# A change to a kernel

A Trainium2 kernel in raw Bass. Each change is traced through the code before it is run; then its result is given, and at the end why.

## The inputs

From the reference program:

~~~python
kernel_name = 'mk_cond_resid_d2_seqx_r2_6278c0'
_drawn_inputs = setup_inputs
def setup_inputs(seed: int=0):
    np.random.seed(seed)
    _w = jnp.asarray
    def _rec_inputs():
        import jax
        import jax.numpy as jnp
        _rk = jax.random.key(seed)
        x = -7.109e-05 + 0.9999 * jax.random.normal(jax.random.fold_in(_rk, 1), (32, 128, 2048), jnp.float32)
        _lenS = 128 - jax.random.randint(jax.random.fold_in(_rk, 7), (32,), 0, max(1, 128 // 4) + 1, jnp.int32)
        _lenS2 = 128 - jax.random.randint(jax.random.fold_in(_rk, 8), (32,), 0, max(1, 128 // 4) + 1, jnp.int32)
        itok_B_0_15 = jax.random.randint(jax.random.fold_in(_rk, 11), (32,), 0, 16, jnp.int32)
        itok_B_3_7 = jax.random.randint(jax.random.fold_in(_rk, 12), (32,), 3, 8, jnp.int32)
        return (x, itok_B_0_15, itok_B_3_7)
    x, itok_B_0_15, itok_B_3_7 = _rec_inputs()
    def _L0_cond_setup():
        import jax, jax.numpy as jnp
        import numpy as np
        B, C, T = (64, 128, 2048)
        S, D = (16, 128)
        key = jax.random.key(seed)
        k1, k2, k3 = jax.random.split(key, 3)
        x = jax.random.normal(k1, (B, C, T), dtype=jnp.float32)
        condition = jax.random.randint(k2, (B,), 0, S, dtype=jnp.int64)
        bound = float(np.sqrt(6.0 / C))
        weights = jax.random.uniform(k3, (S, C, D), dtype=jnp.float32, minval=-bound, maxval=bound)
        return {'x': x, 'condition': condition, 'weights': weights}
    _L0_cond_all = _L0_cond_setup()
    _L0_cond_in = {k: v for k, v in _L0_cond_all.items() if k in ('weights',)}
    del _L0_cond_all
    def _L1_cond_setup():
        import jax, jax.numpy as jnp
        import numpy as np
        MAX_LORAS, OUT, IN = (8, 2048, 2048)
        B, S = (4, 1024)
        key = jax.random.key(seed)
        k1, k2, k3 = jax.random.split(key, 3)
        x = jax.random.normal(k1, (B, S, IN), dtype=jnp.float32)
        weight = jax.random.normal(k2, (MAX_LORAS, OUT, IN), dtype=jnp.float32) * 0.02
        adapter_ids = jax.random.randint(k3, (B,), 0, MAX_LORAS, dtype=jnp.int32)
        return {'x': x, 'weight': weight, 'adapter_ids': adapter_ids}
    _L1_cond_all = _L1_cond_setup()
    _L1_cond_in = {k: v for k, v in _L1_cond_all.items() if k in ('weight',)}
    del _L1_cond_all
    return {'x': x, 'itok_B_0_15': itok_B_0_15, 'itok_B_3_7': itok_B_3_7, 'L0_cond_weights': _L0_cond_in['weights'], 'L1_cond_weight': _L1_cond_in['weight']}
def setup_inputs(seed=0):
    import zlib
    import numpy as np
    out = dict(_drawn_inputs(seed))
    spreads = {}
    factors = {}
    for name, (base, spread) in spreads.items():
        noise = np.random.default_rng([zlib.crc32(name.encode()), seed]).standard_normal(out[name].shape)
        drawn = base * np.exp(spread * noise) if base else spread * noise
        out[name] = jnp.asarray(drawn.astype(out[name].dtype))
    for name, factor in factors.items():
        out[name] = (out[name] * factor).astype(out[name].dtype)
    return out
~~~

## The kernel

This version passes the check below.

~~~python
from contextlib import ExitStack
import concourse.bass as bass
from concourse import mybir
F32 = mybir.dt.float32
F32R = mybir.dt.float32r
I32 = mybir.dt.int32
ALU = mybir.AluOpType
COPY = mybir.ActivationFunctionType.Copy
AX_X = mybir.AxisListType.X
ds = bass.ds
P = 128
B = 32
T = 2048
NC = 512
CHUNKS = T // NC
STEPS = CHUNKS * B
KB = T // P
SQ = 32
QUAD = P // SQ
PIECES = 4
KP = KB // PIECES
PF = SQ * KP
XF = T // QUAD
OA = NC // SQ
WBUF = KB * NC
HALF = KP * NC // 2
RAMP = 4
AHEAD = 2
UP, DOWN = (0, 1), (2, 3)
XQ = T // PIECES
EXPERTS = 8
MAXQ = 32
DMA = 16
def build(nc, x, cond, adapter, w0, w1, out):
    ctx = ExitStack()
    with ctx:
        def sb(name, shape, dt=F32):
            return ctx.enter_context(nc.sbuf_tensor(name, shape, dt))
        def ps(name, shape):
            return ctx.enter_context(nc.psum_tensor(name, shape, F32))
        def sem(name):
            return ctx.enter_context(nc.semaphore(name))
        w_high = sb("w_high", [P, 2 * WBUF], F32R)
        w_low = sb("w_low", [P, 2 * WBUF], F32R)
        w_nat = [sb(f"w_nat{s}", [P, OA * PF]) for s in range(2)]
        w_turn = [sb(f"w_turn{s}", [P, KP * NC]) for s in range(2)]
        x_nat = sb("x_nat", [P, QUAD * XF])
        x_turn = sb("x_turn", [P, KB * P])
        x_high = [sb(f"x_high{s}", [P, KB * P], F32R) for s in range(2)]
        x_low = [sb(f"x_low{s}", [P, KB * P], F32R) for s in range(2)]
        z_raw = sb("z_raw", [P, NC])
        z_high = sb("z_high", [P, NC], F32R)
        z_low = sb("z_low", [P, NC], F32R)
        a_full = [sb(f"a_full{s}", [P, P]) for s in range(2)]
        a_high = sb("a_high", [P, P], F32R)
        a_low = sb("a_low", [P, P], F32R)
        out_sb = [sb(f"out_sb{s}", [P, NC]) for s in range(2)]
        ident = sb("ident", [P, P])
        chunk_seq, counting, key_row, not_before, at_step, own, before, before_group, hot = (
            x_turn[:, i * P:(i + 1) * P] for i in range(9))
        by_group = hot[:, 0:2 * MAXQ]
        grid = x_turn[:, 9 * P:9 * P + EXPERTS * B].rearrange("p (e b) -> p e b", b=B)
        has = x_turn[:, 11 * P:11 * P + EXPERTS * B].rearrange("p (e b) -> p e b", b=B)
        small = x_turn[:, 13 * P:15 * P]
        counts, score, expert_no = (small[:, i * EXPERTS:(i + 1) * EXPERTS] for i in range(3))
        from_last, other, place, in_first, order = (small[:, 32 + i * B:32 + (i + 1) * B] for i in range(5))
        lead = small[0:1, 32 + 5 * B:32 + 5 * B + 8]
        part_i = sb("part_i", [P, 1], I32)
        seq_i = sb("seq_i", [P, 1], I32)
        quad_i = sb("quad_i", [P, 1], I32)
        ids_row = sb("ids_row", [P, B], I32)
        cond_i = sb("cond_i", [P, 1], I32)
        expert_i = sb("expert_i", [P, 1], I32)
        best_i = sb("best_i", [P, 1], I32)
        first_e = sb("first_e", [P, 1], I32)
        cols = sb("cols", [P, 16])
        COLS = ["seq", "cond", "result", "group", "first_row", "first_eye", "one",
                "quad", "key", "group_key", "rank", "start", "first", "row", "next_group", "expert"]
        def col(first, last=None):
            return cols[:, COLS.index(first):COLS.index(last or first) + 1]
        SEQ, COND, RESULT, GROUP = range(4)
        step_tab = sb("step_tab", [4, STEPS + 2], I32)
        buffer_tab = sb("buffer_tab", [4, STEPS + 2], I32)
        ROW, EYE, FIRST = range(3)
        group_tab = sb("group_tab", [3, 2 * MAXQ + 2], I32)
        first_row_tab = sb("first_row_tab", [1, 1], I32)
        first_seq_tab = sb("first_seq_tab", [1, 8], I32)
        z_ps = [ps(f"z_ps{s}", [P, NC]) for s in range(RAMP)]
        out_ps = ps("out_ps", [P, NC])
        group_ps, group_tab_ps, step_ps = z_ps[1][:, 0:1], z_ps[1][0:3, P:P + 2 * MAXQ], z_ps[0][0:4, 0:STEPS]
        ids_loaded = sem("ids_loaded")
        own_loaded = sem("own_loaded")
        consts_made = sem("consts_made")
        sort_step = sem("sort_step")
        sort_mm = sem("sort_mm")
        first_known = sem("first_known")
        tables_made = sem("tables_made")
        w_loaded = [sem(f"w_loaded{s}") for s in range(2)]
        w_diag = sem("w_diag")
        w_half_turned = sem("w_half_turned")
        w_turned = sem("w_turned")
        w_rounded = sem("w_rounded")
        w_ready = sem("w_ready")
        xq_loaded = [sem(f"xq_loaded{s}") for s in range(RAMP)]
        xq_turned = sem("xq_turned")
        xq_high_made = sem("xq_high_made")
        xq_split = sem("xq_split")
        x_loaded = sem("x_loaded")
        x_turned = sem("x_turned")
        x_high_made = sem("x_high_made")
        x_split = sem("x_split")
        a_loaded = [sem(f"a_loaded{s}") for s in range(2)]
        a_ready = sem("a_ready")
        a_high_made = sem("a_high_made")
        a_split = sem("a_split")
        gemm_done = sem("gemm_done")
        z_copied = sem("z_copied")
        z_split = sem("z_split")
        out_made = sem("out_made")
        out_copied = sem("out_copied")
        out_stored = [sem(f"out_stored{s}") for s in range(2)]
        ramp_high = [x_high[0][:], x_high[1][:]] + [w_high[:, WBUF + s * T:WBUF + (s + 1) * T] for s in (2, 3)]
        ramp_low = [x_low[0][:], x_low[1][:]] + [w_low[:, WBUF + s * T:WBUF + (s + 1) * T] for s in (2, 3)]
        block = ctx.enter_context(nc.Block())
        def by_step(eng, row, t, most, tab=step_tab):
            return eng.value_load(tab[row:row + 1, ds(t, 1)], min_val=0, max_val=most)
        def of_group(eng, row, q, most, least=0):
            return eng.value_load(group_tab[row:row + 1, ds(q, 1)], min_val=least, max_val=most)
        def count_groups(eng):
            return by_step(eng, GROUP, STEPS - 1, MAXQ - 1) + 1
        def load_sequence(eng, b):
            for j in range(QUAD):
                eng.dma_start(x_nat[j * SQ:(j + 1) * SQ, :].rearrange("p (a f) -> p a f", a=QUAD),
                              x[ds(b, 1), :, j * XF:(j + 1) * XF].rearrange("o (a p) f -> p (o a) f", p=SQ))\
                    .then_inc(x_loaded, DMA)
        rows = w1.rearrange("e o i -> (e o) i")
        def first_row(eng):
            return eng.value_load(first_row_tab[:], min_val=0, max_val=rows.shape[0] - NC)
        def first_seq(eng, s):
            return eng.value_load(first_seq_tab[:, s:s + 1], min_val=0, max_val=B - 1)
        def load_piece(eng, m, row, quads):
            chunk = rows[ds(row, NC), :].rearrange("(a p) i -> p a i", p=SQ)
            for j in quads:
                i0 = j * XF + m * PF
                eng.dma_start(w_nat[m % 2][j * SQ:(j + 1) * SQ, :].rearrange("p (a f) -> p a f", f=PF),
                              chunk[:, :, i0:i0 + PF]).then_inc(w_loaded[m % 2], DMA)
        def load_x_quarter(eng, m, s, b, quads):
            for j in quads:
                i0 = j * XF + m * PF
                eng.dma_start(x_nat[j * SQ:(j + 1) * SQ, s * XQ:(s + 1) * XQ].rearrange("p (a f) -> p a f", a=QUAD),
                              x[ds(b, 1), :, i0:i0 + PF].rearrange("o (a p) f -> p (o a) f", p=SQ))\
                    .then_inc(xq_loaded[s], DMA)
        @block.sync
        def _(sp):
            sp.dma_start(ids_row[:], adapter.partition_broadcast(P)).then_inc(ids_loaded, DMA)
            sp.dma_start(cond_i[:], bass.AP(cond.tensor, 0, [[0, CHUNKS], [1, B], [1, 1]])).then_inc(own_loaded, DMA)
            sp.dma_start(expert_i[:], bass.AP(adapter.tensor, 0, [[0, CHUNKS], [1, B], [1, 1]])).then_inc(own_loaded, DMA)
            sp.wait_ge(first_known, 1)
            row0 = first_row(sp)
            load_piece(sp, 0, row0, UP)
            sp.wait_ge(first_known, 2)
            seqs = {}
            for s in (0, 2):
                seqs[s] = first_seq(sp, s)
                load_x_quarter(sp, 0, s, seqs[s], UP + DOWN)
            for m in range(1, PIECES):
                sp.wait_ge(w_turned, m + 1)
                load_piece(sp, m, row0, UP + DOWN)
                for s in (0, 2):
                    sp.wait_ge(xq_turned, (m - 1) * RAMP + s + 1)
                    load_x_quarter(sp, m, s, seqs[s], UP + DOWN)
            sp.wait_ge(tables_made, 2)
            row1 = of_group(sp, ROW, 1, rows.shape[0] - NC)
            for i in range(AHEAD):
                b = by_step(sp, SEQ, RAMP + i, B - 1)
                for m in range(PIECES):
                    if i == 0:
                        sp.wait_ge(xq_turned, (PIECES - 1) * RAMP + m + 1)
                    else:
                        sp.wait_ge(x_turned, 2 * (RAMP + i - 1) + m // 2 + 1)
                    load_x_quarter(sp, m, m, b, UP + DOWN)
                sp.wait_ge(w_turned, PIECES + i + 1)
                load_piece(sp, i, row1, UP + DOWN)
            for m in range(AHEAD, PIECES):
                sp.wait_ge(w_turned, PIECES + m + 1)
                load_piece(sp, m, row1, UP + DOWN)
            with sp.Fori(2, count_groups(sp)) as q:
                row = of_group(sp, ROW, q, rows.shape[0] - NC)
                for m in range(PIECES):
                    sp.wait_ge(w_turned, q * PIECES + m + 1)
                    load_piece(sp, m, row, UP + DOWN)
        @block.gpsimd
        def _(pool):
            pool.sem_inc(x_split, 2 * RAMP)
            nc.gpsimd.iota(grid, [[1, EXPERTS], [0, B]], channel_multiplier=0,
                           allow_small_or_imprecise_dtypes=True).then_inc(consts_made, 1)
            nc.gpsimd.iota(expert_no, [[1, EXPERTS]], channel_multiplier=0,
                           allow_small_or_imprecise_dtypes=True).then_inc(consts_made, 1)
            nc.gpsimd.iota(from_last, [[-1, B]], base=B, channel_multiplier=0,
                           allow_small_or_imprecise_dtypes=True).then_inc(consts_made, 1)
            nc.gpsimd.memset(ident[:], 0.0).then_inc(consts_made, 1)
            nc.gpsimd.iota(chunk_seq.rearrange("p (c b) -> p c b", b=B), [[512, CHUNKS], [1, B]], channel_multiplier=0,
                           allow_small_or_imprecise_dtypes=True).then_inc(consts_made, 1)
            nc.gpsimd.iota(counting, [[1, P]], channel_multiplier=0,
                           allow_small_or_imprecise_dtypes=True).then_inc(consts_made, 1)
            nc.gpsimd.iota(part_i[:], [[0, 1]], channel_multiplier=1).then_inc(consts_made, 1)
            pool.wait_ge(consts_made, 4)
            nc.gpsimd.affine_select(out=ident[:], in_=ident[:], compare_op=ALU.not_equal, fill=1.0, base=0,
                                    pattern=[[-1, P]], channel_multiplier=1).then_inc(consts_made, 1)
            pool.wait_ge(consts_made, CONSTS)
            def x_rest(t, s, halves=(0, 1)):
                for h in halves:
                    half = slice(h * T // 2, (h + 1) * T // 2)
                    pool.wait_ge(x_high_made, t * 2 + (h + 1))
                    nc.gpsimd.tensor_tensor(x_low[s][:, half], x_turn[:, half], x_high[s][:, half], ALU.subtract)\
                        .then_inc(x_split, 1)
            def z_rest(t):
                pool.wait_ge(z_copied, 2 * t + 2)
                nc.gpsimd.tensor_tensor(z_low[:], z_raw[:], z_high[:], ALU.subtract).then_inc(z_split, 1)
            def add_eye(s, loads):
                pool.wait_ge(a_loaded[s], loads * DMA)
                nc.gpsimd.tensor_tensor(a_full[s][:], a_full[s][:], ident[:], ALU.add).then_inc(a_ready, 1)
            def a_rest(t, s):
                pool.wait_ge(a_high_made, t + 1)
                nc.gpsimd.tensor_tensor(a_low[:], a_full[s][:], a_high[:], ALU.subtract).then_inc(a_split, 1)
            for m in range(PIECES):
                for s in range(RAMP):
                    part = slice(m * XQ, (m + 1) * XQ)
                    pool.wait_ge(xq_high_made, m * RAMP + s + 1)
                    nc.gpsimd.tensor_tensor(ramp_low[s][:, part], x_turn[:, s * XQ:(s + 1) * XQ], ramp_high[s][:, part],
                                            ALU.subtract).then_inc(xq_split, 1)
                if m == 0:
                    add_eye(0, 1)
                if m == 1:
                    a_rest(0, 0)
                    add_eye(1, 1)
            z_rest(0)
            x_rest(4, 0, (0,))
            a_rest(1, 1)
            z_rest(1)
            x_rest(4, 0, (1,))
            add_eye(0, 2)
            a_rest(2, 0)
            z_rest(2)
            add_eye(1, 2)
            a_rest(3, 1)
            z_rest(3)
            x_rest(5, 1)
            add_eye(0, 3)
            a_rest(4, 0)
            with pool.Fori(RAMP // 2, STEPS // 2 - 1) as p:
                for s in (1, 0):
                    t = 2 * p + (2 - s)
                    z_rest(t - 1)
                    x_rest(t + 1, 1 - s)
                    add_eye(s, p + (2 - s))
                    a_rest(t, s)
            z_rest(STEPS - 2)
            add_eye(1, STEPS // 2)
            a_rest(STEPS - 1, 1)
        @block.scalar
        def _(act):
            act.sem_inc(out_copied, 1)
            act.sem_inc(x_loaded, (RAMP + AHEAD) * QUAD * DMA)
            act.sem_inc(x_high_made, 2 * RAMP)
            def load_x(t):
                load_sequence(act, by_step(act, SEQ, t, B - 1))
            def load_a(t, s):
                c = by_step(act, COND, t, w0.shape[0] - 1)
                act.dma_start(a_full[s][:], w0[ds(c, 1), :, :].rearrange("o c d -> (o c) d"))\
                    .then_inc(a_loaded[s], DMA)
            def take_x(t, s):
                for h in range(2):
                    half = slice(h * T // 2, (h + 1) * T // 2)
                    act.wait_ge(x_turned, t * 2 + (h + 1))
                    nc.scalar.activation(x_high[s][:, half], x_turn[:, half], COPY).then_inc(x_high_made, 1)
            def take_z(t, s, raw=True):
                act.wait_ge(gemm_done, t + 2)
                if raw:
                    nc.scalar.activation(z_raw[:], z_ps[s][:], COPY).then_inc(z_copied, 1)
                nc.scalar.activation(z_high[:], z_ps[s][:], COPY).then_inc(z_copied, 1)
            def take_out(t, s, stored):
                at = by_step(act, RESULT, t, B * P * T - NC)
                if stored is not None:
                    act.wait_ge(out_stored[s], stored * DMA)
                act.wait_ge(out_made, t + 1)
                nc.scalar.activation(out_sb[s][:], out_ps[:], COPY).then_inc(out_copied, 1)
                act.wait_ge(out_copied, t + 2)
                act.dma_start(bass.AP(out.tensor, at, [[T, P], [1, NC]]), out_sb[s][:]).then_inc(out_stored[s], DMA)
            def take_a(t, s):
                act.wait_ge(a_ready, t + 1)
                nc.scalar.activation(a_high[:], a_full[s][:], COPY).then_inc(a_high_made, 1)
            def beside(t, s, stored, more=True):
                take_z(t - 1, 1 - s)
                if more:
                    take_x(t + 1, 1 - s)
                    load_x(t + 2)
                    act.wait_ge(a_split, t)
                    load_a(t + 1, 1 - s)
                take_out(t - 1, 1 - s, stored)
                take_a(t, s)
            act.wait_ge(consts_made, CONSTS)
            nc.scalar.activation(out_sb[0][:, 0:1], ident[:, 0:1], COPY)
            act.wait_ge(first_known, 1)
            load_piece(act, 0, first_row(act), DOWN)
            act.wait_ge(first_known, 2)
            seqs = {}
            for s in (1, 3):
                seqs[s] = first_seq(act, s)
                load_x_quarter(act, 0, s, seqs[s], DOWN + UP)
            def round_w(m, h):
                if h == 0:
                    act.wait_ge(w_half_turned, m + 1)
                else:
                    act.wait_ge(w_turned, m + 3)
                at = m * KP * NC + h * HALF
                nc.scalar.activation(w_high[:, at:at + HALF], w_turn[m % 2][:, h * HALF:(h + 1) * HALF], COPY)\
                    .then_inc(w_rounded, 1)
            def round_x_quarter(m, s):
                act.wait_ge(xq_turned, m * RAMP + s + 1)
                nc.scalar.activation(ramp_high[s][:, m * XQ:(m + 1) * XQ], x_turn[:, s * XQ:(s + 1) * XQ], COPY)\
                    .then_inc(xq_high_made, 1)
            for m in range(PIECES):
                round_w(m, 0)
                round_x_quarter(m, 0)
                round_w(m, 1)
                for s in range(1, RAMP):
                    round_x_quarter(m, s)
                    if s in seqs and m < PIECES - 1:
                        load_x_quarter(act, m + 1, s, seqs[s], DOWN + UP)
                if m == 0:
                    act.wait_ge(tables_made, 2)
                    load_a(0, 0)
                    load_a(1, 1)
                if m == 1:
                    take_a(0, 0)
                if m == 2:
                    act.wait_ge(a_split, 1)
                    load_a(2, 0)
            take_z(0, 0)
            take_x(4, 0)
            take_out(0, 0, None)
            take_a(1, 1)
            act.wait_ge(out_made, 1)
            take_z(1, 1)
            act.wait_ge(a_split, 2)
            load_a(3, 1)
            take_out(1, 1, None)
            take_a(2, 0)
            act.wait_ge(out_made, 2)
            take_z(2, 2)
            take_x(5, 1)
            load_x(6)
            act.wait_ge(a_split, 3)
            load_a(4, 0)
            take_out(2, 0, 1)
            take_a(3, 1)
            act.wait_ge(out_made, 3)
            take_z(3, 3)
            act.wait_ge(a_split, 4)
            load_a(5, 1)
            take_out(3, 1, 1)
            take_a(4, 0)
            with act.Fori(RAMP // 2, STEPS // 2 - 1) as p:
                beside(2 * p + 1, 1, p)
                beside(2 * p + 2, 0, p)
            beside(STEPS - 1, 1, STEPS // 2 - 1, more=False)
            take_z(STEPS - 1, 1, raw=False)
            take_out(STEPS - 1, 1, STEPS // 2 - 1)
            for s in range(2):
                act.wait_ge(out_stored[s], STEPS // 2 * DMA)
        @block.vector
        def _(dve):
            done = [0]
            def link(instruction):
                done[0] += 1
                instruction.then_inc(sort_step, 1)
                dve.wait_ge(sort_step, done[0])
            dve.sem_inc(w_turned, 2)
            dve.sem_inc(x_turned, 2 * RAMP)
            nc.vector.memset(cols[:], 0.0).then_inc(sort_step, 1)
            nc.vector.memset(step_tab[:], 0).then_inc(sort_step, 1)
            done[0] = 2
            dve.wait_ge(consts_made, CONSTS)
            nc.vector.tensor_scalar(seq_i[:], part_i[:], B - 1, None, ALU.bitwise_and).then_inc(sort_step, 1)
            nc.vector.tensor_scalar(quad_i[:], part_i[:], P - B, None, ALU.bitwise_and).then_inc(sort_step, 1)
            done[0] += 2
            dve.wait_ge(sort_step, done[0])
            nc.vector.tensor_copy(col("seq"), seq_i[:]).then_inc(sort_step, 1)
            nc.vector.tensor_copy(col("quad"), quad_i[:]).then_inc(sort_step, 1)
            nc.vector.tensor_scalar(col("result"), quad_i[:], float(NC // B), None, ALU.mult).then_inc(sort_step, 1)
            nc.vector.memset(col("one"), 1.0).then_inc(sort_step, 1)
            done[0] += 4
            dve.wait_ge(sort_step, done[0])
            link(nc.vector.scalar_tensor_tensor(out=col("result"), in0=col("seq"), scalar=float(P * T),
                                                in1=col("result"), op0=ALU.mult, op1=ALU.add))
            dve.wait_ge(ids_loaded, DMA)
            link(nc.vector.tensor_tensor(has, ids_row[:].unsqueeze(1).to_broadcast([P, EXPERTS, B]), grid, ALU.is_equal))
            link(nc.vector.tensor_reduce(counts, has, AX_X, ALU.add))
            link(nc.vector.scalar_tensor_tensor(out=score, in0=counts, scalar=float(EXPERTS), in1=expert_no,
                                                op0=ALU.mult, op1=ALU.add))
            link(nc.vector.tensor_reduce(best_i[:], score, AX_X, ALU.max))
            link(nc.vector.tensor_scalar(first_e[:], best_i[:], EXPERTS - 1, None, ALU.bitwise_and))
            nc.vector.tensor_scalar(first_row_tab[:], first_e[0:1, :], T.bit_length() - 1, None, ALU.logical_shift_left)\
                .then_inc(first_known, 1)
            link(nc.vector.tensor_tensor(in_first, ids_row[:], first_e[:].to_broadcast([P, B]), ALU.is_equal))
            link(nc.vector.tensor_tensor(order, in_first, from_last, ALU.mult))
            link(nc.vector.max(lead, order[0:1, :]))
            nc.vector.tensor_scalar(first_seq_tab[:], lead, -1.0, float(B), ALU.mult, ALU.add).then_inc(first_known, 1)
            link(nc.vector.tensor_tensor(other, ids_row[:], first_e[:].to_broadcast([P, B]), ALU.not_equal))
            link(nc.vector.scalar_tensor_tensor(out=place, in0=ids_row[:], scalar=1.0, in1=other,
                                                op0=ALU.add, op1=ALU.mult))
            link(nc.vector.scalar_tensor_tensor(
                out=key_row.rearrange("p (c b) -> p c b", b=B),
                in0=place.unsqueeze(1).to_broadcast([P, CHUNKS, B]), scalar=float(B),
                in1=chunk_seq.rearrange("p (c b) -> p c b", b=B), op0=ALU.mult, op1=ALU.add))
            link(nc.vector.tensor_tensor(own, key_row, ident[:], ALU.mult))
            link(nc.vector.reduce_sum(col("key"), own, AX_X))
            nc.vector.tensor_scalar(before, key_row, col("key"), None, ALU.is_lt).then_inc(sort_step, 1)
            nc.vector.tensor_tensor(col("group_key"), col("key"), col("seq"), ALU.subtract).then_inc(sort_step, 1)
            nc.vector.tensor_scalar(not_before, key_row, col("key"), None, ALU.is_ge).then_inc(sort_step, 1)
            done[0] += 3
            dve.wait_ge(sort_step, done[0])
            nc.vector.tensor_scalar(before_group, key_row, col("group_key"), None, ALU.is_lt).then_inc(sort_step, 1)
            nc.vector.reduce_sum(col("rank"), before, AX_X).then_inc(sort_step, 1)
            done[0] += 2
            dve.wait_ge(sort_step, done[0])
            link(nc.vector.reduce_sum(col("start"), before_group, AX_X))
            link(nc.vector.tensor_tensor(col("first"), col("rank"), col("start"), ALU.is_equal))
            assert done[0] == RANKED
            nc.vector.tensor_scalar(at_step, counting, col("rank"), None, ALU.is_equal).then_inc(sort_step, 1)
            dve.wait_ge(own_loaded, 2 * DMA)
            nc.vector.tensor_copy(col("cond"), cond_i[:]).then_inc(sort_step, 1)
            nc.vector.tensor_copy(col("expert"), expert_i[:]).then_inc(sort_step, 1)
            nc.vector.tensor_scalar(col("row"), col("quad"), float(NC // B), None, ALU.mult).then_inc(sort_step, 1)
            nc.vector.tensor_tensor(col("first_eye"), col("quad"), col("first"), ALU.mult).then_inc(sort_step, 1)
            done[0] += 5
            dve.wait_ge(sort_step, done[0])
            link(nc.vector.scalar_tensor_tensor(out=col("row"), in0=col("expert"), scalar=float(T),
                                                in1=col("row"), op0=ALU.mult, op1=ALU.add))
            nc.vector.tensor_tensor(col("first_row"), col("row"), col("first"), ALU.mult).then_inc(sort_step, 1)
            dve.wait_ge(sort_mm, 1)
            nc.vector.tensor_scalar(col("group"), group_ps, -1.0, None, ALU.add).then_inc(sort_step, 1)
            nc.vector.tensor_copy(col("next_group"), group_ps).then_inc(sort_step, 1)
            done[0] += 3
            dve.wait_ge(sort_step, done[0])
            nc.vector.tensor_scalar(by_group[:, 0:MAXQ], counting[:, 0:MAXQ], col("group"), None,
                                    ALU.is_equal).then_inc(sort_step, 1)
            nc.vector.tensor_scalar(by_group[:, MAXQ:], counting[:, 0:MAXQ], col("next_group"), None,
                                    ALU.is_ge).then_inc(sort_step, 1)
            done[0] += 2
            assert done[0] == GROUPED
            dve.wait_ge(sort_mm, 2)
            nc.vector.tensor_copy(group_tab[:, 0:2 * MAXQ], group_tab_ps).then_inc(tables_made, 1)
            dve.wait_ge(sort_mm, 3)
            link(nc.vector.tensor_copy(step_tab[:, 0:STEPS], step_ps))
            nc.vector.tensor_scalar(buffer_tab[:], step_tab[:], 1, WBUF.bit_length() - 1, ALU.bitwise_and,
                                    ALU.logical_shift_left).then_inc(tables_made, 1)
            def add_identity(n, m, eye):
                squares = bass.AP(w_nat[m % 2], m * KP * PF, [[OA * PF, P], [PF + SQ, KP], [1, SQ]])
                one = ident[:, ds(eye, SQ)].unsqueeze(1).to_broadcast([P, KP, SQ])
                nc.vector.tensor_tensor(squares, squares, one, ALU.add).then_inc(w_diag, 1)
                dve.wait_ge(w_diag, n + 1)
            def turn(m, r0, r1):
                nat = w_nat[m % 2][:].rearrange("p (a r c) -> p r a c", r=KP, c=SQ)
                turned = w_turn[m % 2][:].rearrange("p (r a c) -> p r a c", r=KP, c=SQ)
                return nc.vector.transpose(turned[:, r0:r1], nat[:, r0:r1])
            def turn_x_by_quarters(i):
                for m in range(PIECES):
                    dve.wait_ge(xq_loaded[m], (PIECES + i + 1) * (QUAD * DMA))
                    if i == 0:
                        dve.wait_ge(xq_split, (PIECES - 1) * RAMP + m + 1)
                    else:
                        dve.wait_ge(x_split, 2 * (RAMP + i - 1) + m // 2 + 1)
                    part = slice(m * XQ, (m + 1) * XQ)
                    turned = nc.vector.transpose(x_turn[:, part].rearrange("p (k a c) -> p k a c", a=QUAD, c=SQ),
                                                 x_nat[:, part].rearrange("p (a k c) -> p k a c", a=QUAD, c=SQ))
                    if m % 2 == 1:
                        turned.then_inc(x_turned, 1)
            def turn_x(t, ahead):
                dve.wait_ge(x_loaded, t * (QUAD * DMA) + (ahead + 1) * (QUAD * DMA))
                for h in range(2):
                    blocks = slice(h * KB // 2, (h + 1) * KB // 2)
                    dve.wait_ge(x_split, t * 2 + (2 * ahead - 1 + h))
                    nc.vector.transpose(x_turn[:].rearrange("p (k a c) -> p k a c", a=QUAD, c=SQ)[:, blocks],
                                        x_nat[:].rearrange("p (a k c) -> p k a c", a=QUAD, c=SQ)[:, blocks])\
                        .then_inc(x_turned, 1)
            def turn_x_quarter(m, s):
                dve.wait_ge(xq_loaded[s], (m + 1) * (QUAD * DMA))
                if m > 0:
                    dve.wait_ge(xq_split, (m - 1) * RAMP + s + 1)
                part = slice(s * XQ, (s + 1) * XQ)
                nc.vector.transpose(x_turn[:, part].rearrange("p (k a c) -> p k a c", a=QUAD, c=SQ),
                                    x_nat[:, part].rearrange("p (a k c) -> p k a c", a=QUAD, c=SQ)).then_inc(xq_turned, 1)
            def low_half(m, h):
                at = m * KP * NC + h * HALF
                dve.wait_ge(w_rounded, 2 * m + h + 1)
                return nc.vector.tensor_tensor(w_low[:, at:at + HALF], w_turn[m % 2][:, h * HALF:(h + 1) * HALF],
                                               w_high[:, at:at + HALF], ALU.subtract)
            for m in range(PIECES):
                dve.wait_ge(w_loaded[m % 2], (m // 2 + 1) * (QUAD * DMA))
                add_identity(m, m, 0)
                if m >= 2:
                    dve.wait_ge(w_ready, m - 1)
                turn(m, 0, KP // 2).then_inc(w_half_turned, 1)
                turn_x_quarter(m, 0)
                turn(m, KP // 2, KP).then_inc(w_turned, 1)
                low_half(m, 0)
                turn_x_quarter(m, 1)
                low_half(m, 1).then_inc(w_ready, 1)
                turn_x_quarter(m, 2)
                turn_x_quarter(m, 3)
            def prepare(q, buf, eye, m):
                n = q * PIECES + m
                at = buf * WBUF + m * KP * NC
                high = w_high[:, at:at + KP * NC]
                low = w_low[:, at:at + KP * NC]
                dve.wait_ge(w_loaded[m % 2], (q * 2 + m // 2 + 1) * (QUAD * DMA))
                add_identity(n, m, eye)
                dve.wait_ge(w_ready, n - 1)
                turn(m, 0, KP).then_inc(w_turned, 1)
                dve.wait_ge(w_turned, n + 3)
                nc.vector.tensor_copy(high, w_turn[m % 2][:]).then_inc(w_rounded, 1)
                dve.wait_ge(w_rounded, n + PIECES + 1)
                nc.vector.tensor_tensor(low, w_turn[m % 2][:], high, ALU.subtract).then_inc(w_ready, 1)
            def turn_ahead(start, end):
                with dve.If(end > start):
                    with dve.Fori(start, end) as t:
                        turn_x(t, 2)
            def beside_first():
                eye = of_group(dve, EYE, 1, P - SQ)
                end = of_group(dve, FIRST, MAXQ + 1, STEPS - 1, RAMP)
                turn_x_by_quarters(0)
                prepare(1, 1, eye, 0)
                turn_x_by_quarters(1)
                prepare(1, 1, eye, 1)
                with dve.If(end > 4):
                    turn_x(4, 2)
                dve.wait_ge(gemm_done, 4)
                prepare(1, 1, eye, 2)
                with dve.If(end > 5):
                    turn_x(5, 2)
                dve.wait_ge(gemm_done, 5)
                prepare(1, 1, eye, 3)
                turn_ahead(6, end)
            def beside(q, buf):
                eye = of_group(dve, EYE, q + 1, P - SQ)
                start = of_group(dve, FIRST, q + MAXQ, STEPS - 1, RAMP)
                end = of_group(dve, FIRST, q + (MAXQ + 1), STEPS - 1, RAMP)
                dve.wait_ge(gemm_done, start + 1)
                for m in range(PIECES):
                    prepare(q + 1, buf, eye, m)
                    if m == 0:
                        turn_x(start, 2)
                    elif m < PIECES - 1:
                        with dve.If(end > start + m):
                            turn_x(start, m + 2)
                    else:
                        turn_ahead(start + m, end)
            beside_first()
            with dve.Fori(1, count_groups(dve) - 1, 2) as q:
                beside(q, 0)
                beside(q + 1, 1)
            last_start = of_group(dve, FIRST, count_groups(dve) + (MAXQ - 1), STEPS - 1, RAMP)
            turn_ahead(last_start, STEPS - 1)
            dve.wait_ge(z_copied, 2 * STEPS - 1)
            nc.vector.tensor_tensor(z_low[:], z_ps[1][:], z_high[:], ALU.subtract).then_inc(z_split, 1)
        @block.tensor
        def _(pe):
            pe.sem_inc(gemm_done, 1)
            pe.wait_ge(sort_step, RANKED)
            nc.tensor.matmul(group_ps, not_before, col("first"), start=True, stop=True).then_inc(sort_mm, 1)
            pe.wait_ge(sort_step, GROUPED)
            nc.tensor.matmul(group_tab_ps, col("first_row", "one"), by_group, start=True, stop=True).then_inc(sort_mm, 1)
            nc.tensor.matmul(step_ps, col("seq", "group"), at_step, start=True, stop=True).then_inc(sort_mm, 1)
            pe.wait_ge(tables_made, 2)
            def of_step(t):
                return by_step(pe, GROUP, t, MAXQ - 1), by_step(pe, GROUP, t, WBUF, buffer_tab)
            def high_passes(t, s, q, at, first=0, end=KB):
                for k in range(first, end):
                    if k % (KB // 2) == 0:
                        pe.wait_ge(x_high_made, t * 2 + (1 + 2 * k // KB))
                    if k % KP == 0:
                        pe.wait_ge(w_ready, q * PIECES + (k // KP + 1))
                    xs = x_high[s][:, k * P:(k + 1) * P]
                    nc.tensor.matmul(z_ps[s][:], xs, w_high[:, ds(at + k * NC, NC)], start=(k == 0), stop=False)
                    nc.tensor.matmul(z_ps[s][:], xs, w_low[:, ds(at + k * NC, NC)], start=False, stop=False)
            def low_pass(t, s, at):
                for k in range(KB):
                    if k % (KB // 2) == 0:
                        pe.wait_ge(x_split, t * 2 + (1 + 2 * k // KB))
                    xs = x_low[s][:, k * P:(k + 1) * P]
                    last = nc.tensor.matmul(z_ps[s][:], xs, w_high[:, ds(at + k * NC, NC)],
                                            start=False, stop=(k == KB - 1))
                last.then_inc(gemm_done, 1)
            def by_a(t, copies):
                pe.wait_ge(z_copied, copies)
                pe.wait_ge(a_split, t + 1)
                pe.wait_ge(out_copied, t + 1)
                nc.tensor.matmul(out_ps[:], a_high[:], z_high[:], start=True, stop=False)
                nc.tensor.matmul(out_ps[:], a_low[:], z_high[:], start=False, stop=False)
                pe.wait_ge(z_split, t + 1)
                nc.tensor.matmul(out_ps[:], a_high[:], z_low[:], start=False, stop=True).then_inc(out_made, 1)
            def step(t, s):
                q, at = of_step(t)
                high_passes(t, s, q, at)
                by_a(t - 1, t * 2)
                low_pass(t, s, at)
            def ramp_piece(m, s):
                ks = range(m * KP, (m + 1) * KP)
                pe.wait_ge(xq_high_made, m * RAMP + s + 1)
                for k in ks:
                    if k % (KP // 2) == 0:
                        pe.wait_ge(w_rounded, 2 * k // KP + 1)
                    nc.tensor.matmul(z_ps[s][:], ramp_high[s][:, k * P:(k + 1) * P], w_high[:, k * NC:(k + 1) * NC],
                                     start=(k == 0), stop=False)
                pe.wait_ge(xq_split, m * RAMP + s + 1)
                for k in ks:
                    nc.tensor.matmul(z_ps[s][:], ramp_low[s][:, k * P:(k + 1) * P], w_high[:, k * NC:(k + 1) * NC],
                                     start=False, stop=False)
                pe.wait_ge(w_ready, m + 1)
                for k in ks:
                    last = nc.tensor.matmul(z_ps[s][:], ramp_high[s][:, k * P:(k + 1) * P], w_low[:, k * NC:(k + 1) * NC],
                                            start=False, stop=(k == KB - 1))
                return last
            for m in range(PIECES - 1):
                for s in range(RAMP):
                    ramp_piece(m, s)
            for s in range(RAMP):
                if s == RAMP - 1:
                    by_a(0, 2)
                ramp_piece(PIECES - 1, s).then_inc(gemm_done, 1)
            q, at = of_step(RAMP)
            high_passes(RAMP, 0, q, at, 0, KP)
            by_a(1, 4)
            high_passes(RAMP, 0, q, at, KP, 3 * KP)
            by_a(2, 6)
            high_passes(RAMP, 0, q, at, 3 * KP)
            low_pass(RAMP, 0, at)
            by_a(3, 8)
            with nc.Fori(RAMP // 2, STEPS // 2 - 1, engines=(mybir.EngineType.PE,), hint_back_edge=True) as p:
                step(2 * p + 1, 1)
                step(2 * p + 2, 0)
            step(STEPS - 1, 1)
            by_a(STEPS - 1, 2 * STEPS - 1)
CONSTS = 8
RANKED = 29
GROUPED = 40
_INS = ["x", "itok_B_0_15", "itok_B_3_7", "L0_cond_weights", "L1_cond_weight"]
def kernel(**inputs):
    import numpy as np
    import concourse.bacc as bacc
    from concourse.bass_utils import run_bass_kernel_spmd
    nc = bacc.Bacc("TRN2", target_bir_lowering=False, num_devices=1, dynamic_dma_scratch_size=1024)
    arrays, args = {}, []
    for name in _INS:
        a = np.ascontiguousarray(inputs[name])
        arrays[f"in_{name}"] = a
        args.append(nc.dram_tensor(f"in_{name}", a.shape, mybir.dt.from_np(a.dtype), kind="ExternalInput").ap())
    args.append(nc.dram_tensor("out", (B, P, T), F32, kind="ExternalOutput").ap())
    build(nc, *args)
    r = run_bass_kernel_spmd(nc, [arrays], core_ids=[0])
    return r.results[0]["out"]
~~~

## The check

Each version is built for the chip and then run in the instruction-level simulator with its race detector on. The run must end, and the outputs must be finite and agree with the reference within bounds. A version can fail by a data race, a semaphore race, a deadlock, NaN or inf, wrong values, a read of memory that it has not written, or a refusal by the build. The simulator fills memory that was never written with NaN and refuses most reads of bytes that still belong to an earlier tile.

## Change 1, to the kernel above

~~~diff
--- before.py
+++ after.py
@@ -26,7 +26,8 @@
 HALF = KP * NC // 2
 RAMP = 4
 AHEAD = 2
-UP, DOWN = (0, 1), (2, 3)
+WARM = 9
+FORTH, BACK = (0, 2, 1, 3), (2, 0, 3, 1)
 XQ = T // PIECES
 EXPERTS = 8
 MAXQ = 32
@@ -155,20 +156,19 @@
             sp.dma_start(ids_row[:], adapter.partition_broadcast(P)).then_inc(ids_loaded, DMA)
             sp.dma_start(cond_i[:], bass.AP(cond.tensor, 0, [[0, CHUNKS], [1, B], [1, 1]])).then_inc(own_loaded, DMA)
             sp.dma_start(expert_i[:], bass.AP(adapter.tensor, 0, [[0, CHUNKS], [1, B], [1, 1]])).then_inc(own_loaded, DMA)
-            sp.wait_ge(first_known, 1)
+            sp.wait_ge(first_known, 2)
+            seqs = {0: first_seq(sp, 0)}
+            load_x_quarter(sp, 0, 0, seqs[0], FORTH)
             row0 = first_row(sp)
-            load_piece(sp, 0, row0, UP)
-            sp.wait_ge(first_known, 2)
-            seqs = {}
-            for s in (0, 2):
-                seqs[s] = first_seq(sp, s)
-                load_x_quarter(sp, 0, s, seqs[s], UP + DOWN)
+            seqs[2] = first_seq(sp, 2)
+            sp.wait_ge(w_loaded[0], QUAD * DMA)
+            load_x_quarter(sp, 0, 2, seqs[2], FORTH)
             for m in range(1, PIECES):
                 sp.wait_ge(w_turned, m + 1)
-                load_piece(sp, m, row0, UP + DOWN)
+                load_piece(sp, m, row0, FORTH)
                 for s in (0, 2):
                     sp.wait_ge(xq_turned, (m - 1) * RAMP + s + 1)
-                    load_x_quarter(sp, m, s, seqs[s], UP + DOWN)
+                    load_x_quarter(sp, m, s, seqs[s], FORTH)
             sp.wait_ge(tables_made, 2)
             row1 = of_group(sp, ROW, 1, rows.shape[0] - NC)
             for i in range(AHEAD):
@@ -178,17 +178,17 @@
                         sp.wait_ge(xq_turned, (PIECES - 1) * RAMP + m + 1)
                     else:
                         sp.wait_ge(x_turned, 2 * (RAMP + i - 1) + m // 2 + 1)
-                    load_x_quarter(sp, m, m, b, UP + DOWN)
-                sp.wait_ge(w_turned, PIECES + i + 1)
-                load_piece(sp, i, row1, UP + DOWN)
-            for m in range(AHEAD, PIECES):
+                    load_x_quarter(sp, m, m, b, FORTH)
+            for m in range(PIECES):
+                if m == 1:
+                    sp.wait_ge(x_loaded, (RAMP + AHEAD + 1) * (QUAD * DMA))
                 sp.wait_ge(w_turned, PIECES + m + 1)
-                load_piece(sp, m, row1, UP + DOWN)
+                load_piece(sp, m, row1, FORTH)
             with sp.Fori(2, count_groups(sp)) as q:
                 row = of_group(sp, ROW, q, rows.shape[0] - NC)
                 for m in range(PIECES):
                     sp.wait_ge(w_turned, q * PIECES + m + 1)
-                    load_piece(sp, m, row, UP + DOWN)
+                    load_piece(sp, m, row, FORTH)
         @block.gpsimd
         def _(pool):
             pool.sem_inc(x_split, 2 * RAMP)
@@ -234,18 +234,18 @@
                 if m == 1:
                     a_rest(0, 0)
                     add_eye(1, 1)
+            add_eye(0, 2)
             z_rest(0)
-            x_rest(4, 0, (0,))
+            x_rest(4, 0)
             a_rest(1, 1)
             z_rest(1)
-            x_rest(4, 0, (1,))
-            add_eye(0, 2)
+            x_rest(5, 1, (0,))
             a_rest(2, 0)
             z_rest(2)
+            x_rest(5, 1, (1,))
             add_eye(1, 2)
             a_rest(3, 1)
             z_rest(3)
-            x_rest(5, 1)
             add_eye(0, 3)
             a_rest(4, 0)
             with pool.Fori(RAMP // 2, STEPS // 2 - 1) as p:
@@ -279,12 +279,14 @@
                 if raw:
                     nc.scalar.activation(z_raw[:], z_ps[s][:], COPY).then_inc(z_copied, 1)
                 nc.scalar.activation(z_high[:], z_ps[s][:], COPY).then_inc(z_copied, 1)
-            def take_out(t, s, stored):
+            def evict(t, s, stored):
                 at = by_step(act, RESULT, t, B * P * T - NC)
                 if stored is not None:
                     act.wait_ge(out_stored[s], stored * DMA)
                 act.wait_ge(out_made, t + 1)
                 nc.scalar.activation(out_sb[s][:], out_ps[:], COPY).then_inc(out_copied, 1)
+                return at
+            def store(t, s, at):
                 act.wait_ge(out_copied, t + 2)
                 act.dma_start(bass.AP(out.tensor, at, [[T, P], [1, NC]]), out_sb[s][:]).then_inc(out_stored[s], DMA)
             def take_a(t, s):
@@ -297,17 +299,15 @@
                     load_x(t + 2)
                     act.wait_ge(a_split, t)
                     load_a(t + 1, 1 - s)
-                take_out(t - 1, 1 - s, stored)
+                store(t - 1, 1 - s, evict(t - 1, 1 - s, stored))
                 take_a(t, s)
             act.wait_ge(consts_made, CONSTS)
             nc.scalar.activation(out_sb[0][:, 0:1], ident[:, 0:1], COPY)
             act.wait_ge(first_known, 1)
-            load_piece(act, 0, first_row(act), DOWN)
+            load_piece(act, 0, first_row(act), BACK)
             act.wait_ge(first_known, 2)
-            seqs = {}
-            for s in (1, 3):
-                seqs[s] = first_seq(act, s)
-                load_x_quarter(act, 0, s, seqs[s], DOWN + UP)
+            seqs = {s: first_seq(act, s) for s in (1, 3)}
+            load_x_quarter(act, 0, 1, seqs[1], BACK)
             def round_w(m, h):
                 if h == 0:
                     act.wait_ge(w_half_turned, m + 1)
@@ -321,13 +321,18 @@
                 nc.scalar.activation(ramp_high[s][:, m * XQ:(m + 1) * XQ], x_turn[:, s * XQ:(s + 1) * XQ], COPY)\
                     .then_inc(xq_high_made, 1)
             for m in range(PIECES):
+                if m == 0:
+                    round_x_quarter(m, 0)
                 round_w(m, 0)
-                round_x_quarter(m, 0)
+                if m > 0:
+                    round_x_quarter(m, 0)
                 round_w(m, 1)
                 for s in range(1, RAMP):
                     round_x_quarter(m, s)
+                    if m == 0 and s == 1:
+                        load_x_quarter(act, 0, 3, seqs[3], BACK)
                     if s in seqs and m < PIECES - 1:
-                        load_x_quarter(act, m + 1, s, seqs[s], DOWN + UP)
+                        load_x_quarter(act, m + 1, s, seqs[s], BACK)
                 if m == 0:
                     act.wait_ge(tables_made, 2)
                     load_a(0, 0)
@@ -339,34 +344,35 @@
                     load_a(2, 0)
             take_z(0, 0)
             take_x(4, 0)
-            take_out(0, 0, None)
+            at = evict(0, 0, None)
             take_a(1, 1)
-            act.wait_ge(out_made, 1)
             take_z(1, 1)
+            store(0, 0, at)
             act.wait_ge(a_split, 2)
             load_a(3, 1)
-            take_out(1, 1, None)
-            take_a(2, 0)
-            act.wait_ge(out_made, 2)
-            take_z(2, 2)
             take_x(5, 1)
             load_x(6)
+            at = evict(1, 1, None)
+            take_a(2, 0)
+            take_z(2, 2)
+            store(1, 1, at)
             act.wait_ge(a_split, 3)
             load_a(4, 0)
-            take_out(2, 0, 1)
+            at = evict(2, 0, 1)
             take_a(3, 1)
-            act.wait_ge(out_made, 3)
             take_z(3, 3)
+            store(2, 0, at)
             act.wait_ge(a_split, 4)
             load_a(5, 1)
-            take_out(3, 1, 1)
+            at = evict(3, 1, 1)
             take_a(4, 0)
+            store(3, 1, at)
             with act.Fori(RAMP // 2, STEPS // 2 - 1) as p:
                 beside(2 * p + 1, 1, p)
                 beside(2 * p + 2, 0, p)
             beside(STEPS - 1, 1, STEPS // 2 - 1, more=False)
             take_z(STEPS - 1, 1, raw=False)
-            take_out(STEPS - 1, 1, STEPS // 2 - 1)
+            store(STEPS - 1, 1, evict(STEPS - 1, 1, STEPS // 2 - 1))
             for s in range(2):
                 act.wait_ge(out_stored[s], STEPS // 2 * DMA)
         @block.vector
@@ -498,15 +504,21 @@
                 return nc.vector.tensor_tensor(w_low[:, at:at + HALF], w_turn[m % 2][:, h * HALF:(h + 1) * HALF],
                                                w_high[:, at:at + HALF], ALU.subtract)
             for m in range(PIECES):
+                if m == 0:
+                    turn_x_quarter(m, 0)
                 dve.wait_ge(w_loaded[m % 2], (m // 2 + 1) * (QUAD * DMA))
                 add_identity(m, m, 0)
                 if m >= 2:
                     dve.wait_ge(w_ready, m - 1)
                 turn(m, 0, KP // 2).then_inc(w_half_turned, 1)
-                turn_x_quarter(m, 0)
+                if m > 0:
+                    turn_x_quarter(m, 0)
                 turn(m, KP // 2, KP).then_inc(w_turned, 1)
+                if m == 0:
+                    turn_x_quarter(m, 1)
                 low_half(m, 0)
-                turn_x_quarter(m, 1)
+                if m > 0:
+                    turn_x_quarter(m, 1)
                 low_half(m, 1).then_inc(w_ready, 1)
                 turn_x_quarter(m, 2)
                 turn_x_quarter(m, 3)
@@ -531,11 +543,11 @@
                 eye = of_group(dve, EYE, 1, P - SQ)
                 end = of_group(dve, FIRST, MAXQ + 1, STEPS - 1, RAMP)
                 turn_x_by_quarters(0)
-                prepare(1, 1, eye, 0)
                 turn_x_by_quarters(1)
-                prepare(1, 1, eye, 1)
                 with dve.If(end > 4):
                     turn_x(4, 2)
+                prepare(1, 1, eye, 0)
+                prepare(1, 1, eye, 1)
                 dve.wait_ge(gemm_done, 4)
                 prepare(1, 1, eye, 2)
                 with dve.If(end > 5):
@@ -574,6 +586,9 @@
             nc.tensor.matmul(group_tab_ps, col("first_row", "one"), by_group, start=True, stop=True).then_inc(sort_mm, 1)
             nc.tensor.matmul(step_ps, col("seq", "group"), at_step, start=True, stop=True).then_inc(sort_mm, 1)
             pe.wait_ge(tables_made, 2)
+            def warm_up():
+                for _ in range(WARM):
+                    nc.tensor.matmul(out_ps[:, 0:P], ident[:], ident[:], start=True, stop=True)
             def of_step(t):
                 return by_step(pe, GROUP, t, MAXQ - 1), by_step(pe, GROUP, t, WBUF, buffer_tab)
             def high_passes(t, s, q, at, first=0, end=KB):
@@ -606,24 +621,38 @@
                 high_passes(t, s, q, at)
                 by_a(t - 1, t * 2)
                 low_pass(t, s, at)
+            def x_by_w(xs, ws, m, s, halves, stop=False):
+                for k in range(m * KP + halves[0] * KP // 2, m * KP + (halves[-1] + 1) * KP // 2):
+                    if ws is w_high and xs is ramp_high and k % (KP // 2) == 0:
+                        pe.wait_ge(w_rounded, 2 * k // KP + 1)
+                    last = nc.tensor.matmul(z_ps[s][:], xs[s][:, k * P:(k + 1) * P], ws[:, k * NC:(k + 1) * NC],
+                                            start=(k == 0 and ws is w_high and xs is ramp_high),
+                                            stop=(stop and k == KB - 1))
+                return last
+            def high_high(m, s, halves=(0, 1)):
+                pe.wait_ge(xq_high_made, m * RAMP + s + 1)
+                x_by_w(ramp_high, w_high, m, s, halves)
+            def low_high(m, s, halves=(0, 1)):
+                pe.wait_ge(xq_split, m * RAMP + s + 1)
+                x_by_w(ramp_low, w_high, m, s, halves)
+            def high_low(m, s):
+                pe.wait_ge(w_ready, m + 1)
+                return x_by_w(ramp_high, w_low, m, s, (0, 1), stop=True)
             def ramp_piece(m, s):
-                ks = range(m * KP, (m + 1) * KP)
-                pe.wait_ge(xq_high_made, m * RAMP + s + 1)
-                for k in ks:
-                    if k % (KP // 2) == 0:
-                        pe.wait_ge(w_rounded, 2 * k // KP + 1)
-                    nc.tensor.matmul(z_ps[s][:], ramp_high[s][:, k * P:(k + 1) * P], w_high[:, k * NC:(k + 1) * NC],
-                                     start=(k == 0), stop=False)
-                pe.wait_ge(xq_split, m * RAMP + s + 1)
-                for k in ks:
-                    nc.tensor.matmul(z_ps[s][:], ramp_low[s][:, k * P:(k + 1) * P], w_high[:, k * NC:(k + 1) * NC],
-                                     start=False, stop=False)
-                pe.wait_ge(w_ready, m + 1)
-                for k in ks:
-                    last = nc.tensor.matmul(z_ps[s][:], ramp_high[s][:, k * P:(k + 1) * P], w_low[:, k * NC:(k + 1) * NC],
-                                            start=False, stop=(k == KB - 1))
-                return last
-            for m in range(PIECES - 1):
+                high_high(m, s)
+                low_high(m, s)
+                return high_low(m, s)
+            warm_up()
+            for h in range(2):
+                high_high(0, 0, (h,))
+                low_high(0, 0, (h,))
+            high_high(0, 1)
+            high_low(0, 0)
+            low_high(0, 1)
+            high_low(0, 1)
+            for s in range(2, RAMP):
+                ramp_piece(0, s)
+            for m in range(1, PIECES - 1):
                 for s in range(RAMP):
                     ramp_piece(m, s)
             for s in range(RAMP):
~~~

### Trace

1. The hunks in order.
 - Constants: `UP`, `DOWN` become `FORTH`, `BACK`; `WARM` is new.
 - SP start: x quarter 0 comes first, piece 0 is left to ACT, and a wait on `w_loaded[0]` is added.
 - SP middle: both ahead sequences come before the group 1 pieces, with a new wait on `x_loaded`.
 - Pool: `add_eye(0, 2)` and the halves of `x_rest` move.
 - ACT: `take_out` is split into `evict` and `store`, three `out_made` waits go, and the start and ramp are reordered.
 - DVE: early x quarters move, and `turn_x(4, 2)` goes before two `prepare` calls.
 - PE: `warm_up` writes `out_ps`, and `ramp_piece` is split into passes, interleaved for m=0.

2. Names and counts. `FORTH` = (0,2,1,3) and `BACK` = (2,0,3,1) each name all four quads. ACT's `load_piece(act, 0, first_row(act), BACK)` alone gives `w_loaded[0]` 4·16 = 64, where two and two came before. Each x quarter still adds 64. No use of `UP`, `DOWN` or `take_out` remains: `beside` and the tail use `store(..., evict(...))`.

3. Does the start deadlock? SP waits `w_loaded[0]` at 64, met by ACT after `first_known` 1. DVE's `turn_x_quarter(0, 0)` needs `xq_loaded[0]` 64, issued by SP before that wait. It gives `xq_turned` 1, which ACT's early `round_x_quarter(0, 0)` wants. DVE then gives `w_half_turned` 1 and `w_turned` 3 before `turn_x_quarter(0, 1)`, whose load ACT issued ahead of its loop. ACT rounds both w halves (`w_rounded` 2), meeting both `low_half` waits, then rounds x quarter 1 and issues the load for s=3. DVE's `turn_x_quarter(0, 3)` gets it. SP's s=2 load depends only on w. No cycle.

4. Does the earlier turn overwrite sorting scratch? `turn_x_quarter(0, 0)` writes `x_turn` columns 0 to 511: `chunk_seq`, `counting`, `key_row`, `not_before`. The `w_diag` wait used to stand before it and no longer does. The Trainium skill's page on VectorE warns that its DRAIN does not make a same-engine read-after-write safe; for this overwrite, too, completions need checking. The last reads of `counting` are the two `by_group` instructions, which bring `sort_step` to 40; PE waits GROUPED = 40, and DVE waits `sort_mm` 2 and 3. `not_before` is read by the first PE matmul, covered by the same waits. `chunk_seq` and `key_row` readers are linked or counted. `lead` lies at column 1664 and above, in quarter 3, and its reader's completion is `first_known` 2, on which SP's load depends. Ordered.

5. The x quarter reloads. ACT at m=0, s=1 issues load (0,3), then (1,1), the latter after `xq_turned` 2. Load (1,3) follows `round_x_quarter(0, 3)`, which waits `xq_turned` 4, itself after `xq_loaded[3]` reached 64. No two loads share that semaphore in flight.

6. `warm_up`: nine F32 matmuls of `ident` into `out_ps[:, 0:P]`. `ident` was finished at `consts_made` 8, which DVE awaited before the `sort_step` values PE waits on. SBUF to PSUM, 128 columns, one bank: legal. Nobody reads `out_ps` before `evict(0, 0, None)`, which waits `out_made` 1. `by_a(0, 2)` starts with start=True and writes the whole bank. PE writes land in issue order by the skill's PSUM page.

7. The PE passes. For s=0, h=0: k runs 0 to 1, wait `w_rounded` 1, start at k=0. `low_high` covers the same k. For h=1: k 2 to 3, wait `w_rounded` 2. Then `high_high(0, 1)` starts in `z_ps[1]`, another bank, so the skill's rule that `first_mm` clears only its own bank leaves group 0 intact. Its former contents, `group_ps` and the table, were read before `tables_made` 2. `high_low(0, 0)` waits `w_ready` 1, given by DVE without PE. For m=3, `high_low` covers k 12 to 15, stops at 15 and returns the last matmul for `gemm_done`. Both `is` tests compare the same objects. Each s still receives all three products for each k exactly once.

8. Are the removed `out_made` waits covered? `take_z(1, 1)` overwrites `z_raw` and `z_high`. `evict(0, 0, None)` before it waits `out_made` 1, and PE signalled that after `z_split` 1. Likewise `evict(1, 1, None)` waits 2 before `take_z(2, 2)`, `evict(2, 0, 1)` waits 3 before `take_z(3, 3)`, and `evict(3, 1, 1)` waits 4 before the loop. The same waits guard `a_high`.

9. The delayed stores. `store(0, 0, at)` waits `out_copied` 2 = 1+1 and is issued before `at` is reassigned. `evict(2, 0, 1)` needs `out_stored[0]` 16, from that store. `evict(3, 1, 1)` needs `out_stored[1]` 16, from `store(1, 1, at)` before it. `store(3, 1, at)` precedes the loop; at p=2 the evicts need 32 and 32, both issued. The last evict in slot 1 needs 63·16, whose stores are all earlier.

10. Pool order. `add_eye(0, 2)` waits `a_loaded[0]` 32, from ACT's `load_a(2, 0)` at m=2, after `a_split` 1. It needs nothing from `z_rest(0)`. `a_ready` stays in step order 0, 1, 2, 3, 4. `x_rest(4, 0)` needs `x_high_made` 10, which ACT gives before `evict(0, 0, None)`. Its target `x_low[0]` is free since `z_rest(0)` saw `z_copied` 2, hence `gemm_done` 2. `x_rest(5, 1, (0,))` needs 11: ACT reaches `take_x(5, 1)` after `a_split` 2, already given by `a_rest(1, 1)`. The overwritten `x_high[1]` and `x_low[1]` are free at `gemm_done` 3.

11. DVE's moved `turn_x(4, 2)`: it needs `x_loaded` 4·64+3·64 = 448 (384 preset plus `load_x(6)`) and `x_split` 11 and 12. The value 12 comes after `z_rest(2)`, so after `out_made` 2. Does PE then need group 1 weights that DVE is withholding? Experts are 3 to 7, so the commonest has at least 7 of 32 sequences, and group 0 covers steps 0 to 6. PE's step 4 asks only `w_ready` 1 to 4. No cycle; `end` exceeds 5 too.

12. SP's new wait is also for 448, from `load_x(6)`, which precedes any need for `w_ready` 5. `load_x(7)` cannot add early: it follows `x_turned` 14, after DVE saw 448. Pieces still wait `w_turned` 5, 6, 7, 8 for their `w_nat` buffers. `load_x(6)` follows `take_x(5, 1)`, which saw `x_turned` 12, so `x_nat` is free.

13. Aliases of ramp slots 2 and 3 in the second w buffer: `prepare` m=2 and m=3 still follow `gemm_done` 4 and 5; m=0 and 1 write other columns. Closed.

14. No fault was found. The riskiest access is the first x turn over scratch columns 0 to 511, closed by `dve.wait_ge(sort_mm, 3)`; next is the early `turn_x(4, 2)`, closed by the size of group 0. The forecast is a pass.

Verdict before the run: it passes the check (chance of passing: 90 in 100).

### Result

The version passed the check.

## Why change 1 passed

A near version failed with a semaphore race:

~~~text
SemaphoreRace: SP (I-3582) waits for semaphore $107 w_loaded0 >= 32, which can be met by Activation (I-894) (incremented it to 16), Activation (I-897) (incremented it to 32) and also by Activation (I-902) (incremented it to 48), Activation (I-907) (incremented it to 64): on hardware the wait may pass after either.
~~~

From that version to this one:

~~~diff
--- before.py
+++ after.py
@@ -162,5 +162,5 @@
             row0 = first_row(sp)
             seqs[2] = first_seq(sp, 2)
-            sp.wait_ge(w_loaded[0], 2 * DMA)
+            sp.wait_ge(w_loaded[0], QUAD * DMA)
             load_x_quarter(sp, 0, 2, seqs[2], FORTH)
             for m in range(1, PIECES):
@@ -240,11 +240,11 @@
             a_rest(1, 1)
             z_rest(1)
+            x_rest(5, 1, (0,))
             a_rest(2, 0)
             z_rest(2)
+            x_rest(5, 1, (1,))
             add_eye(1, 2)
-            x_rest(5, 1, (0,))
             a_rest(3, 1)
             z_rest(3)
-            x_rest(5, 1, (1,))
             add_eye(0, 3)
             a_rest(4, 0)
@@ -351,10 +351,10 @@
             act.wait_ge(a_split, 2)
             load_a(3, 1)
+            take_x(5, 1)
+            load_x(6)
             at = evict(1, 1, None)
             take_a(2, 0)
             take_z(2, 2)
             store(1, 1, at)
-            take_x(5, 1)
-            load_x(6)
             act.wait_ge(a_split, 3)
             load_a(4, 0)
@@ -545,9 +545,8 @@
                 turn_x_by_quarters(0)
                 turn_x_by_quarters(1)
-                dve.wait_ge(z_split, RAMP)
+                with dve.If(end > 4):
+                    turn_x(4, 2)
                 prepare(1, 1, eye, 0)
                 prepare(1, 1, eye, 1)
-                with dve.If(end > 4):
-                    turn_x(4, 2)
                 dve.wait_ge(gemm_done, 4)
                 prepare(1, 1, eye, 2)
~~~

The start is the easiest place to break. SP now holds `load_x_quarter(sp, 0, 2, seqs[2], FORTH)` behind a semaphore that four separate DMAs raise. ACT's `load_piece(act, 0, first_row(act), BACK)` issues one DMA per quad, each adding 16, so all four make 64. The line `sp.wait_ge(w_loaded[0], QUAD * DMA)` asks for exactly that sum, so only the whole set can meet it. The next increments of `w_loaded[0]`, from piece 2, come from SP itself after this wait.

The near version asked for `2 * DMA`, that is 32. Its message says the wait can be met by I-894 and I-897, and also by I-902 and I-907, which carry the count to 64. That is the line that differs and that the message names. The deciding rule is in the message, and the Trainium skill's DMA page agrees: with several DMAs in flight on one semaphore, an intermediate value does not tell which bytes have landed.

The other differing hunks move `take_x(5, 1)`, `load_x(6)`, the halves of `x_rest(5, 1)` and `turn_x(4, 2)`, and remove a `z_split` wait. The message blames none of them. Whether the near version would fail there after its first fault is not run.

On a chip. No chip run of this version is shown, and a pass in the simulator leaves that open.

The trace in hindsight. Steps 2 and 3 decide the place where the near version broke: four quads of 16 give 64 and SP waits for 64, before any later piece. They check that the sum is reached, but do not say that a partial count such as 32 would be a race, and step 14 ranks the scratch overlay as riskiest instead.

The pass agrees with step 4 (`sort_mm` 3 before the first turn), step 8 (each `evict` carries the `out_made` wait that was removed), and steps 11 and 12: 384 preset plus 64 is 448, and at least 7 sequences share the commonest expert. No step rested on left-out lines.

To carry over. When a change adds a wait on a semaphore raised by several DMAs in flight, check that its value is the full sum of the DMAs up to the end of one batch, and that the next batch cannot be issued before that sum is reached.
